# A change to a kernel

A Trainium2 kernel in raw Bass. Each change is traced through the code before it is run; then its result is given, and at the end why.

## The kernel

This version passes the check below. Parts that the changes do not touch are left out, as marked.

~~~python
import concourse.bass as bass
from concourse import mybir
from contextlib import ExitStack
F32 = mybir.dt.float32
F32R = mybir.dt.float32r
U32 = mybir.dt.uint32
ACT = mybir.ActivationFunctionType
ALU = mybir.AluOpType
AXX = mybir.AxisListType.X
B, C, H, W = 8, 128, 56, 56
HW = H * W
ROWS = 8
# ... lines 13 to 44 left out
def rsqrt_vector(e, r, v, tmp, done, d0):
# ... lines 46 to 48 left out
    e.tensor_tensor(tmp, v, r, ALU.mult).then_inc(done, 1)
    e.wait_ge(done, d0 + 2)
    e.tensor_tensor(tmp, tmp, r, ALU.mult).then_inc(done, 1)
    e.wait_ge(done, d0 + 3)
    e.tensor_scalar(tmp, tmp, -0.5, 1.5, ALU.mult, ALU.add).then_inc(done, 1)
    e.wait_ge(done, d0 + 4)
    e.tensor_tensor(r, r, tmp, ALU.mult).then_inc(done, 1)
    e.wait_ge(done, d0 + 5)
def rnn(nc, mk, a, X, bank, A, Bb, gn_tensor, gn_vector, gn_scalar, x1_dram, g_dram, s_gd, s_mvw, passed):
    CH = 2 * COLS
    with ExitStack() as ctx:
        sb, _, sem = mk(ctx)
# ... lines 61 to 67 left out
        ones = sb("ones", [128, 1])
# ... lines 69 to 72 left out
        pin = [sb(f"w_in_{k}", [C, RIN], F32R) for k in ("hi", "lo")]
        pih = [sb(f"w_ih_{k}", [128, NI, RH], F32R) for k in ("hi", "lo")]
        pout = [sb(f"w_out_{k}", [128, NH, C], F32R) for k in ("hi", "lo")]
        xa = sb("xa", [C, 2, COLS])
        xp = [sb(f"xa_{k}", [C, 2, 2, COLS], F32R) for k in ("hi", "lo")]
        tz = sb("tz", [128, 2, NI, CH])
        inp = sb("inp", [128, NI, CH])
        ip = [sb(f"inp_{k}", [128, 2, NI, CH], F32R) for k in ("hi", "lo")]
        h = sb("h", [128, 4, NH, COLS])
        hp = [sb(f"h_{k}", [128, 4, NH, COLS], F32R) for k in ("hi", "lo")]
# ... lines 83 to 87 left out
        s_w = sem("rnn_weights_loaded")
# ... lines 89 to 96 left out
        s_wh, s_ws = sem("weights_hi_ready"), sem("weights_split")
        s_st = sem("x2_piece_stats")
        x2s = sb("x2_stats", [C, B * NBLK * 6])
        s_y, s_yd = sem("y_product"), sem("y_added")
        s_seed, s_mid = sem("start_states"), sem("mid_state_saved")
# ... lines 102 to 149 left out
        def tensor_pair(pe, P, I, q, y=None, more=True, save=False, seeded=None):
# ... lines 151 to 163 left out
        def pre_tanh(act, I, q):
            act.wait_ge(s_pre, I + 3)
            act.wait_ge(s_inp, I + 1)
            for i in range(NI):
                act.activation(tz[:, q, i, :], bank[4 + q][:, i * CH:(i + 1) * CH], ACT.Tanh, bias=b_in[:, i:i + 1])\
                    .then_inc(s_tz, 1)
        def save_gates(act, k, q):
            act.wait_ge(s_gw[q], k * 16 + 16)
            for m in range(NH):
                act.wait_ge(s_gt, (k * 2 + q) * NH + m + 1)
                act.activation(gst[:, q, m, :], bank[m][:, 0:CH], ACT.Copy).then_inc(s_gs, 1)
        def state(act, P, q, tt, Y):
            if Y is not None:
                act.wait_ge(s_sp, Y * 2 + tt + 1)
            for m in range(NH):
                act.wait_ge(s_g, P * 8 + tt * 4 + m + 17)
                act.activation(h[:, 2 * q + tt, m, :], bank[m][:, tt * COLS:(tt + 1) * COLS], ACT.Tanh,
                               bias=bg[:, 0, m:m + 1]).then_inc(s_h, 1)
        def scalar_pair(act, P, I, q, Y=None, more=True, kept=False):
# ... lines 183 to 185 left out
            if kept:
                act.wait_ge(s_mid, 1)
# ... lines 188 to 198 left out
        def normalise(dve, I, q, tok):
            dve.wait_ge(s_xa, I + 1)
            dve.tensor_tensor(xa[:], xcols(tok), A2[:].rearrange("p n s -> p (n s)").unsqueeze(1)
                              .to_broadcast([C, 2, COLS]), ALU.mult).then_inc(s_xm, 1)
            dve.wait_ge(s_xm, I * 3 + 1)
            dve.tensor_tensor(xa[:], xa[:], B2[:].rearrange("p n s -> p (n s)").unsqueeze(1)
                              .to_broadcast([C, 2, COLS]), ALU.add).then_inc(s_xm, 1)
# ... lines 206 to 225 left out
        def vector_pair(dve, P, I, q, tok, y=None, more=2):
# ... lines 227 to 232 left out
        def restore_gates(dve, P, k, q, first=False):
            dve.wait_ge(s_gl[q], k * 16 + 16)
            for m in range(NH):
                dve.wait_ge(s_h, P * 8 + m + 1)
                if first:
# ... lines 238 to 301 left out
        def piece_stats(dve, n, nth, piece, Y0):
            dve.wait_ge(s_yd, nth * (STAT // 2) + (Y0 + STAT // 2 + 2))
            passed(dve)
            dve.bn_stats(x2s[:, bass.ds((n * NBLK + piece) * 6, 6)],
                         X[:, bass.ds(n * HW + piece * STAT, HW)].rearrange("p (s l) -> p s l", l=L)[:, :, 0:STAT])\
                .then_inc(s_st, 1)
# ... lines 308 to 311 left out
        def first_vector(dve):
# ... lines 313 to 323 left out
            with dve.Fori(1, NBLK - W7 - 1) as nth:
                with dve.Fori(0, RS) as r:
                    body(nth * RS + r + WB, True, True)
                    piece_stats(dve, r, nth - 1, nth + (W7 - 1), 0)
                piece_stats(dve, RS, nth - 1, nth + (W7 - 1), 0)
# ... lines 329 to 334 left out
        def second_vector(dve):
            def body(k, first=False):
                P = k * 2 + PM
                restore_gates(dve, P, k, 0, first)
                add_y(dve, P - 1 - PW, 1, L - 2 if first else k * 4 - 2)
# ... lines 340 to 355 left out
            dve.wait_ge(s_st, B * NBLK)
            passed(dve)
        def again_vector(dve, P0, I0, Y0, st0):
# ... lines 359 to 380 left out
            dve.wait_ge(s_st, st0 + B * NBLK)
# ... lines 382 to 385 left out
        with nc.Block() as block:
            @block.sync
            def _(sp):
                for dst, src in ((w_in[:], a["w_in"]), (w_ih[:], a["w_ih"]), (w_hh[:], a["w_hh"]), (w_out[:], a["w_out"]),
                                 (vecs[:, 0:1], a["gamma"]), (vecs[:, 1:2], a["beta"]), (vecs[:, 2:3], a["b_out"]),
                                 (b_in[:], a["b_in"]), (bg[:, 0, :], a["b_ih"]), (bg[:, 1, :], a["b_hh"])):
                    sp.dma_start(dst, src, allow_slow_non_contiguous=True).then_inc(s_w, 16)
# ... lines 393 to 410 left out
                with sp.If(bad > 0):
                    with sp.Fori(0, SEG - 1) as r:
                        sp.wait_ge(s_yd, r * PM + PM + 2)
                        passed(sp)
                        sp.wait_ge(s_st, r * (B * NBLK) + B * NBLK)
# ... lines 416 to 419 left out
            def _(pool):
# ... lines 421 to 428 left out
                pool.memset(ones[:], 1.0).then_inc(s_verp, 1)
                pool.wait_ge(s_w, 16 * NWL)
                for n, (w, parts) in enumerate(((w_in, pin), (w_ih, pih), (w_out, pout))):
                    pool.wait_ge(s_wh, n + 1)
                    pool.tensor_tensor(parts[1][:], w[:], parts[0][:].bitcast(F32), ALU.subtract).then_inc(s_ws, 1)
                pool.wait_ge(s_h, 4 + NH * WARM)
                pool.tensor_copy(mid[:], h[:, 3]).then_inc(s_mid, 1)
# ... lines 436 to 442 left out
            def _(act):
                gn_scalar(act, 0)
                act.wait_ge(s_w, 16 * NWL)
                for w, parts in ((w_in, pin), (w_ih, pih), (w_out, pout)):
                    act.activation(parts[0][:], w[:], ACT.Copy).then_inc(s_wh, 1)
# ... lines 448 to 459 left out
            def _(dve):
# ... lines 461 to 463 left out
                dve.wait_ge(s_w, 16 * NWL)
# ... lines 465 to 469 left out
                link(dve.tensor_tensor(e1[:], A[:], mvi[:, :, 0], ALU.mult))
                link(dve.tensor_tensor(e1[:], e1[:], Bb[:], ALU.add))
                link(dve.tensor_reduce(mu[:, 0:1], e1[:], AXX, ALU.add))
                link(dve.tensor_scalar(mu[:, 0:1], mu[:, 0:1], 1.0 / B, None, ALU.mult))
                link(dve.tensor_scalar(e1[:], e1[:], mu[:, 0:1], None, ALU.subtract))
                link(dve.tensor_tensor(e1[:], e1[:], e1[:], ALU.mult))
                link(dve.tensor_tensor(e2[:], A[:], A[:], ALU.mult))
                link(dve.tensor_tensor(e2[:], e2[:], mvi[:, :, 1], ALU.mult))
                link(dve.tensor_tensor(e2[:], e2[:], e1[:], ALU.add))
                link(dve.tensor_reduce(mu[:, 1:2], e2[:], AXX, ALU.add))
                link(dve.tensor_scalar(mu[:, 1:2], mu[:, 1:2], 1.0 / B, BN_EPS, ALU.mult, ALU.add))
# ... lines 481 to 483 left out
                link(dve.tensor_tensor(mu[:, 2:3], mu[:, 2:3], vecs[:, 0:1], ALU.mult))
                link(dve.tensor_scalar(e1[:], A[:], mu[:, 2:3], None, ALU.mult))
                link(dve.tensor_scalar(e2[:], Bb[:], mu[:, 0:1], mu[:, 2:3], ALU.subtract, ALU.mult))
                link(dve.tensor_scalar(e2[:], e2[:], vecs[:, 1:2], None, ALU.add))
                link(dve.tensor_copy(A2[:], e1[:].unsqueeze(2).to_broadcast([C, B, SEG])))
                link(dve.tensor_copy(B2[:], e2[:].unsqueeze(2).to_broadcast([C, B, SEG])))
# ... lines 490 to 496 left out
                dve.wait_ge(s_mid, 1)
# ... lines 498 to 500 left out
                dve.tensor_tensor(d, d, d, ALU.mult).then_inc(s_ver, 1)
# ... lines 502 to 517 left out
                        dve.tensor_copy(h[:, 3, :, 1:COLS], start[:, :, 0:COLS - 1]).then_inc(s_seed, 1)
                        dve.wait_ge(s_seed, r * 3 + 8)
                        dve.memset(hs[:, 3, :, :, 0:1], 0.0).then_inc(s_seed, 1)
                        dve.wait_ge(s_rel, r * 16 + 16)
                        again_vector(dve, r * PM + PA, r * PM + PM, r * PM + PM, r * (B * NBLK) + B * NBLK)
                for n in range(B):
                    dve.bn_aggr(mvi[:, n, :], x2s[:, n * NBLK * 6:(n + 1) * NBLK * 6]).then_inc(s_mvw, 1)
            @block.tensor
            def _(pe):
                gn_tensor(pe, 0)
                pe.wait_ge(s_w, 16 * NWL)
                pe.wait_ge(s_ws, 3)
                first_tensor(pe)
                second_tensor(pe)
                pe.wait_ge(s_ver, 4)
                pe.wait_ge(s_verp, 1)
                pe.matmul(bank[0][0:1, 0:1], okc[:, 0:1], ones[:], start=True, stop=True).then_inc(s_verp, 1)
                pe.wait_ge(s_flag, 1)
                bad = pe.value_load(flag[0:1, 0:1], min_val=0, max_val=1)
                with pe.If(bad > 0):
                    with pe.Fori(0, SEG - 1) as r:
                        again_tensor(pe, r * PM + PA, r * PM + PM, r * PM + PM, r * 3 + 9)
def split_product(pe, ps, w, x, first, last):
    pe.matmul(ps, w[0], x[0], start=first, stop=False)
    pe.matmul(ps, w[0], x[1], start=False, stop=False)
    return pe.matmul(ps, w[1], x[0], start=False, stop=last)
BORDERS = 4
def zero_border(e, pad, done):
    for edge in (0, H + 1):
        e.memset(pad[:, :, edge, :].bitcast(F32), 0.0).then_inc(done, 1)
    for edge in (0, W + 1):
        e.memset(pad[:, :, 1:1 + H, edge:edge + 1].bitcast(F32), 0.0).then_inc(done, 1)
RB = 14
NRB = H // RB
TW = W // 2
PART = RB * W
PROD = RB * TW
VROWS = RB + 2
VLEN = VROWS * TW
POINTS = (0, 3, 1, 2)
SLOT = {j: i for i, j in enumerate(POINTS)}
ORDER = (1, 2, 0, 3)
def split_points(dve, raw, tmp, u_hi, u_lo, done, d0):
    w = raw.rearrange("p (y x) c -> p y x c", y=3)
    even, both = tmp[:, 0:384].rearrange("p (y c) -> p y c", y=3), tmp[:, 384:1152].rearrange("p (y e c) -> p y e c", y=3, e=2)
    hi, lo = (u[:].rearrange("p (y s) c -> p y s c", y=3) for u in (u_hi, u_lo))
    dve.tensor_tensor(even, w[:, :, 0, :], w[:, :, 2, :], ALU.add).then_inc(done, 1)
    dve.wait_ge(done, d0 + 1)
    dve.tensor_scalar(even, even, 0.5, None, ALU.mult).then_inc(done, 1)
    dve.wait_ge(done, d0 + 2)
    for e, half in enumerate((0.5, -0.5)):
        dve.scalar_tensor_tensor(both[:, :, e, :], w[:, :, 1, :], half, even, ALU.mult, ALU.add).then_inc(done, 1)
    dve.tensor_copy(hi[:, :, 0:2, :], w[:, :, 0:3:2, :]).then_inc(done, 1)
    dve.wait_ge(done, d0 + 4)
    dve.tensor_copy(hi[:, :, 2:4, :], both).then_inc(done, 1)
    dve.wait_ge(done, d0 + 6)
    dve.tensor_tensor(lo[:, :, 0:2, :], w[:, :, 0:3:2, :], hi[:, :, 0:2, :].bitcast(F32), ALU.subtract).then_inc(done, 1)
    dve.tensor_tensor(lo[:, :, 2:4, :], both, hi[:, :, 2:4, :].bitcast(F32), ALU.subtract).then_inc(done, 1)
SPLIT_STEPS = 8
def masked_conv(nc, mk, a, X, bank, A, Bb, gn_tensor, gn_vector, gn_scalar, s_gd, s_bst, s_mvw, image_stats, passed):
    NQ = NRB * B
    with ExitStack() as ctx:
        sb, _, sem = mk(ctx)
        w3 = sb("w3", [C, 9, C])
        w1 = sb("w1", [C, C])
        on, off = sb("on_grid", [C, C]), sb("off_grid", [C, C])
        b2 = sb("b2", [C, C])
        bsum = sb("bsum", [C, 1])
        u_hi, u_lo = sb("u_hi", [C, 12, C], F32R), sb("u_lo", [C, 12, C], F32R)
# ... lines 587 to 599 stand in the diff
            return t[:, 2 * h:2 * h + 2, :]
        with nc.Block() as block:
            @block.sync
            def _(sp):
                for dst, src in ((w3[:], a["w3"]), (w1[:], a["w1"]), (on[:], a["on_grid"]), (off[:], a["off_grid"]),
                                 (b2[:], a["b2"])):
                    sp.dma_start(dst, src).then_inc(s_w, 16)
            @block.gpsimd
            def _(pool):
                def lo(q):
                    for h in range(2):
# ... lines 611 to 630 stand in the diff
                act.wait_ge(s_gd, 2 * GN_DVE)
                def z_block(n, b):
                    if n >= 2:
                        act.wait_ge(s_pt, 2 * NRB * (n - 1))
                    act.activation(z[:, n % 2, 1 + b * RB:1 + (b + 1) * RB, 1:1 + W],
                                   xrows(n * NRB + b).rearrange("p (r c) -> p r c", c=W), ACT.Identity,
                                   bias=Bb[:, n:n + 1], scale=A[:, n:n + 1]).then_inc(s_z, 1)
                def hi(q):
                    if q >= 3:
                        act.wait_ge(s_m, 4 * (q - 2))
# ... lines 641 to 652 stand in the diff
                z_block(0, 2)
# ... lines 654 to 663 stand in the diff
                        z_block(n + 1, b)
            @block.vector
            def _(dve):
                gn_vector(dve, 1)
                dve.wait_ge(s_w, 80)
                dve.tensor_tensor(w3[:], w3[:], on[:].unsqueeze(1).to_broadcast([C, 9, C]), ALU.mult).then_inc(s_wr, 1)
                dve.tensor_tensor(w1[:], w1[:], off[:], ALU.mult).then_inc(s_wr, 1)
                dve.wait_ge(s_wr, 2)
                dve.tensor_tensor(w3[:, 4, :], w3[:, 4, :], w1[:], ALU.add).then_inc(s_wr, 1)
                dve.tensor_reduce(bsum[:], b2[:], AXX, ALU.add).then_inc(s_wr, 1)
                dve.wait_ge(s_wr, 3)
                def points(q):
                    n, b = divmod(q, NRB)
                    dve.wait_ge(s_z, n * NRB + min(b + 1, NRB - 1) + 1)
                    src = z[:, n % 2]
                    d = [src[:, b * RB:b * RB + VROWS, k:k + W:2] for k in range(3)] + \
                        [src[:, b * RB:b * RB + VROWS, 3:3 + W - 1:2]]
                    t = [pts[:, s, :].rearrange("p (r t) -> p r t", t=TW) for s in range(4)]
                    if q:
                        dve.wait_ge(s_lo, 2 * q - 1)
                    dve.tensor_tensor(t[SLOT[0]], d[0], d[2], ALU.subtract)
                    dve.tensor_tensor(t[SLOT[3]], d[1], d[3], ALU.subtract).then_inc(s_pt, 1)
                    if q:
                        dve.wait_ge(s_lo, 2 * q)
                    dve.tensor_tensor(t[SLOT[1]], d[1], d[2], ALU.add)
# ... lines 689 to 711 stand in the diff
                        ins.then_inc(s_bst, 1)
                        image_stats(dve, n, n + B, stats)
                split_points(dve, w3[:], pts[:].rearrange("p s k -> p (s k)"), u_hi, u_lo, s_u, 0)
                dve.wait_ge(s_u, SPLIT_STEPS)
                points(0)
                points(1)
                for q in range(NQ):
                    if q:
                        last_output(q - 1)
# ... lines 721 to 730 stand in the diff
                gn_tensor(pe, 1)
                pe.wait_ge(s_u, SPLIT_STEPS)
# ... lines 733 to 740 stand in the diff
                            at = slice(dy * TW, dy * TW + PROD)
                            ins = split_product(pe, bank[4 * (q % 2) + j][:, 0:PROD], (u_hi[:, k, :], u_lo[:, k, :]),
                                                (v[:, q % 3, 0, SLOT[j], at], v[:, q % 3, 1, SLOT[j], at]), dy == 0, dy == 2)
                        ins.then_inc(s_m, 1)
def conv_pair(nc, mk, a, X, bank, A, Bb, gn_tensor, gn_vector, gn_scalar, xblk, passed, s_gd, out):
    NQ = 2 * NRB * B
    with ExitStack() as ctx:
        sb, _, sem = mk(ctx)
        bnv = sb("bnv", [C, 8])
        sv = sb("sv", [C, 2])
# ... lines 751 to 756 stand in the diff
        pts = sb("points", [C, 4, VLEN])
        v = sb("v_ring", [C, 3, 2, 4, VLEN], F32R)
        y = sb("y_ring", [C, 2, PART])
        s_w, s_z0 = sem("pair_weights_loaded"), sem("pair_pads_zero")
# ... lines 761 to 767 stand in the diff
               for i in range(2)]
        yp = [y[:, i].rearrange("p (k e) -> p k e", e=2) for i in range(2)]
        def block_of(q):
            n, r = divmod(q, 2 * NRB)
            return n, r // NRB, r % NRB
        def nth(q):
            n, _, b = block_of(q)
# ... lines 775 to 793 stand in the diff
            def _(pool):
                def zero(pad):
                    for edge in (0, H + 1):
                        pool.memset(pad[:, edge, :], 0.0).then_inc(s_z0, 1)
                    for edge in (0, W + 1):
                        pool.memset(pad[:, 1:1 + H, edge:edge + 1], 0.0).then_inc(s_z0, 1)
                def lo(q):
                    for h in range(2):
# ... lines 802 to 807 stand in the diff
                pool.wait_ge(s_u, 2 * SPLIT_STEPS)
                zero(mid)
                for q in range(2, NQ):
                    lo(q)
            @block.scalar
            def _(act):
                gn_scalar(act, 2)
                act.wait_ge(s_k, 1)
                act.activation(root[:], tmp[:], ACT.Sqrt).then_inc(s_kr, 1)
                act.wait_ge(s_gd, 3 * GN_DVE)
                def z_block(n, b):
                    if n:
                        act.wait_ge(s_pt, 2 * (2 * NRB * (n - 1) + NRB))
                    act.activation(z[:, 1 + b * RB:1 + (b + 1) * RB, 1:1 + W],
                                   xrows(n, b).rearrange("p (r c) -> p r c", c=W), ACT.Identity,
                                   bias=Bb[:, n:n + 1], scale=A[:, n:n + 1]).then_inc(s_z, 1)
                def hi(q):
                    if q >= 3:
                        act.wait_ge(s_m, 4 * (q - 2))
                    for h in range(2):
# ... lines 828 to 844 stand in the diff
                                       bias=tv[:, 0:1], scale=sv[:, 0:1]).then_inc(s_mid, 1)
                act.wait_ge(s_z0, BORDERS)
                z_block(0, 0)
                z_block(0, 1)
                z_block(0, 2)
                hi(0)
                z_block(0, 3)
                hi(1)
                act.wait_ge(s_k, 10)
                for q in range(NQ):
                    n, r = divmod(q, 2 * NRB)
                    if q == 1:
                        act.wait_ge(s_z0, 2 * BORDERS)
                    if q:
                        finish(q - 1)
                    first(q)
                    if q + 2 < NQ:
# ... lines 862 to 872 stand in the diff
                dve.tensor_tensor(sv[:], root[:], v4[:, :, 0], ALU.mult).then_inc(s_k, 1)
                dve.wait_ge(s_k, 7)
                dve.tensor_tensor(tmp[:], sv[:], v4[:, :, 2], ALU.mult).then_inc(s_k, 1)
                dve.wait_ge(s_k, 8)
# ... lines 877 to 882 stand in the diff
                    dve.wait_ge(ready, n * NRB + min(b + 1, NRB - 1) + 1)
                    d = [src[:, b * RB:b * RB + VROWS, k:k + W:2] for k in range(3)] + \
                        [src[:, b * RB:b * RB + VROWS, 3:3 + W - 1:2]]
                    t = [pts[:, s, :].rearrange("p (r t) -> p r t", t=TW) for s in range(4)]
                    if q:
                        dve.wait_ge(s_lo, 2 * q - 1)
                    dve.tensor_tensor(t[SLOT[0]], d[0], d[2], ALU.subtract)
                    dve.tensor_tensor(t[SLOT[3]], d[1], d[3], ALU.subtract).then_inc(s_pt, 1)
                    if q:
                        dve.wait_ge(s_lo, 2 * q)
                    dve.tensor_tensor(t[SLOT[1]], d[1], d[2], ALU.add)
                    dve.tensor_tensor(t[SLOT[2]], d[2], d[1], ALU.subtract).then_inc(s_pt, 1)
# ... lines 895 to 948 stand in the diff
                            at = slice(dy * TW, dy * TW + PROD)
                            ins = split_product(pe, bank[4 * (q % 2) + j][:, 0:PROD], (u[i][0][:, k, :], u[i][1][:, k, :]),
                                                (v[:, q % 3, 0, SLOT[j], at], v[:, q % 3, 1, SLOT[j], at]), dy == 0, dy == 2)
                        ins.then_inc(s_m, 1)
def program(nc, a, out, last_stage=4):
    root = ExitStack()
    with root:
        def mk(ctx):
            def sb(n, s, d=F32):
                return ctx.enter_context(nc.sbuf_tensor(n, s, d))
            def ps(n, s, d=F32):
                return ctx.enter_context(nc.psum_tensor(n, s, d))
            def sem(n):
                return ctx.enter_context(nc.semaphore(n))
            return sb, ps, sem
        sb, psm, sem = mk(root)
        x_in = a["x"].rearrange("n c h w -> n c (h w)")
        x1_dram = nc.dram_tensor("x1_backup", [B, C, HW], F32, kind="Internal").ap()
        g_dram = nc.dram_tensor("first_gates", [PW, 128, NH * 2 * COLS], F32, kind="Internal").ap()
        v_img = nc.dram_tensor("v_padded", [C, H + 2, W + 2], F32, kind="Internal").ap()
        v_dram = nc.dram_tensor("v_windows", [B * P2, W2, C], F32, kind="Internal").ap()
        s_root = sem("groupnorm_root")
        s_passed = sem("waits_passed")
        s_w4 = sem("group_matrix_loaded")
        X = sb("X", [C, B * HW + L])
        bank = [psm(f"bank{i}", [128, 512]) for i in range(8)]
        t = {k: sb(k, [C, B]) for k in ("gn_gm", "gn_d", "gn_v")}
        t["group4"] = sb("group4", [C, C])
        mv = sb("mv", [C, B, 2])
        A = sb("A", [C, B])
        Bb = sb("Bb", [C, B])
        bn = sb("bn", [C, NBLK, 6])
        mv1 = sb("mv1", [C, 2])
        gm, gd, gv, group4 = t["gn_gm"], t["gn_d"], t["gn_v"], t["group4"]
        s_gd = sem("groupnorm_vector")
        s_gp = sem("groupnorm_tensor")
        s_mv1 = sem("image_aggregated")
        s_bst = sem("block_stats")
        s_mvw = sem("image_stats")
        def passed(e):
            e.sem_inc(s_passed, 1)
        def gn_tensor(e, g):
            e.wait_ge(s_mvw, B * (g + 1))
            e.wait_ge(s_w4, 16)
            e.matmul(bank[7][:, 0:B], group4[:], mv[:, :, 0], start=True, stop=True).then_inc(s_gp, 1)
            e.wait_ge(s_gd, GN_DVE * g + 4)
            e.matmul(bank[7][:, 0:B], group4[:], gv[:], start=True, stop=True).then_inc(s_gp, 1)
        def gn_vector(e, g):
            d0 = GN_DVE * g
            e.wait_ge(s_mvw, B * (g + 1))
            e.wait_ge(s_gp, GN_PE * g + 1)
            e.tensor_copy(gm[:], bank[7][:, 0:B]).then_inc(s_gd, 1)
            e.wait_ge(s_gd, d0 + 1)
            e.tensor_tensor(gd[:], mv[:, :, 0], gm[:], ALU.subtract).then_inc(s_gd, 1)
            e.wait_ge(s_gd, d0 + 2)
            e.tensor_tensor(gv[:], gd[:], gd[:], ALU.mult).then_inc(s_gd, 1)
            e.wait_ge(s_gd, d0 + 3)
            e.tensor_tensor(gv[:], gv[:], mv[:, :, 1], ALU.add).then_inc(s_gd, 1)
            e.wait_ge(s_gp, GN_PE * g + 2)
            e.tensor_scalar(gv[:], bank[7][:, 0:B], GN_EPS, None, ALU.add).then_inc(s_gd, 1)
            e.wait_ge(s_root, g + 1)
            rsqrt_vector(e, A[:], gv[:], gd[:], s_gd, d0 + 5)
            e.scalar_tensor_tensor(Bb[:], gm[:], -1.0, A[:], ALU.mult, ALU.mult).then_inc(s_gd, 1)
            e.wait_ge(s_gd, d0 + 11)
        def gn_scalar(e, g):
            e.wait_ge(s_gd, GN_DVE * g + 5)
            e.activation(A[:], gv[:], ACT.Sqrt).then_inc(s_root, 1)
        def image_stats(e, n, done, stats=bn):
# ... lines 1017 to 1020 left out
            e.tensor_copy(mv[:, bass.ds(n, 1), :], mv1[:].unsqueeze(1)).then_inc(s_mvw, 1)
        def xblk(n, b):
            return X[:, bass.ds(n * HW + b * BLK, BLK)]
        with ExitStack() as c0:
# ... lines 1025 to 1031 left out
            s_w = sem("weights_loaded")
# ... lines 1033 to 1040 left out
            s_wp, s_ws = sem("window_sums_product"), sem("window_sums_ready")
# ... lines 1042 to 1065 left out
            ident = sb("ident", [C, C])
# ... lines 1067 to 1109 left out
            def input_mean(dve, m):
# ... lines 1111 to 1116 left out
                dve.scalar_tensor_tensor(iv, it, it, mi[:, 1:2], ALU.mult, ALU.add).then_inc(s_id, 1)
# ... lines 1118 to 1126 left out
            def input_scale(dve, m):
# ... lines 1128 to 1130 left out
                dve.scalar_tensor_tensor(it, im, -1.0, ir, ALU.mult, ALU.mult).then_inc(s_id, 1)
                dve.tensor_copy(A[:, bass.ds(m, 1)], ir).then_inc(s_id, 1)
# ... lines 1133 to 1141 left out
            with nc.Block() as block:
                @block.sync
                def _(sp):
                    sp.dma_start(group4[:], a["group4"]).then_inc(s_w4, 16)
                    sp.dma_start(X[:, 0:HW], x_in[0]).then_inc(s_ldx[0], 16)
                    for dst, src in ((w_qkv[:], a["w_qkv"]), (w_o[:], a["w_o"]), (lw[:], a["lepe_w"]),
# ... lines 1148 to 1150 left out
                                     (ident[:], a["ident"]),
                                     (vec[:, 5:6], a["b_q"])):
                        sp.dma_start(dst, src, allow_slow_non_contiguous=True).then_inc(s_w, 16)
# ... lines 1154 to 1224 left out
                def _(pool):
                    zero_border(pool, vpad[:].unsqueeze(1), s_padz)
# ... lines 1227 to 1237 left out
                    with pool.Fori(0, B) as n:
# ... lines 1239 to 1248 left out
                        def norm_first(w, par):
                            for i, pairs in enumerate((slice(0, 2), slice(2, 3))):
# ... lines 1251 to 1253 left out
                                pool.tensor_tensor(Pr[:, par, pairs, :], Pr[:, par, pairs, :],
                                                   rden[:, par, pairs].unsqueeze(2).to_broadcast([C, k, KEYS]), ALU.mult)\
# ... lines 1256 to 1269 left out
                def _(act):
                    def evac_act(act, n, b):
# ... lines 1272 to 1274 left out
                        for i in range(2):
                            ins = act.activation(qT[:, b * NWIN:(b + 1) * NWIN, i * W2:(i + 1) * W2],
                                                 bank[4 * par][:, 0:BLK].rearrange("p (w k) -> p w k", k=W2), ACT.Identity,
                                                 bias=bq[:, i:i + 1], scale=eoq[:, i:i + 1])
# ... lines 1279 to 1281 left out
                        act.activation(vst[:, par, 0:3, :], bank[4 * par + 3][:, 0:384].rearrange("p (i c) -> p i c", c=C),
                                       ACT.Copy)
                        act.activation(vst[0:64, par, 3, :], bank[4 * par + 3][0:64, 384:512], ACT.Copy).then_inc(s_V, 1)
# ... lines 1285 to 1287 left out
                    with act.Fori(0, B) as n:
                        act.wait_ge(s_id, n * IN_DVE + IN_DVE)
                        act.wait_ge(s_O, n * P2 + 3)
                        for b in range(NBLK):
# ... lines 1292 to 1295 left out
                            act.activation(xb[:, b % 2, :].rearrange("p (w r c) -> p w r c", r=ROWS, c=WIN), xw,
                                           ACT.Identity, bias=Bb[:, bass.ds(n, 1)], scale=A[:, bass.ds(n, 1)])\
# ... lines 1298 to 1301 left out
                        def exps(w, par):
                            if not isinstance(w, int):
                                act.wait_ge(s_T, n * P2 + w)
                            for j in range(PAIRS):
                                act.wait_ge(s_mx, (n * P2 + w) * PAIRS + j + 2)
                                act.activation(Pr[:, par, j, :], bank[j][:, 0:KEYS], ACT.Exp,
                                               bias=nmx[:, par, j:j + 1], accum_out=den[:, par, j:j + 1])\
                                    .then_inc(s_ex, 1)
                        def turned(w, par):
                            act.wait_ge(s_T, n * P2 + w + 2)
                            act.wait_ge(s_O, n * P2 + w + 2)
                            for i in range(2):
                                act.activation(PT[:, par, i * 512:(i + 1) * 512], bank[4 + i][:], ACT.Copy)\
# ... lines 1315 to 1319 left out
                        for b in range(2):
                            act.wait_ge(s_lp, n * NBLK + b + 2)
                            act.activation(by_row(lp[:, b, :]), bank[7 - b][:, 0:BLK], ACT.Copy).then_inc(s_le, 1)
# ... lines 1323 to 1340 left out
                def _(dve):
# ... lines 1342 to 1345 left out
                    dve.wait_ge(s_w, 16 * NW)
                    dve.tensor_scalar(eoq[:], eo[:], QSCALE, None, ALU.mult).then_inc(s_cst, 1)
                    dve.tensor_scalar(b64[:], vec[:, 0:2], float(W2), None, ALU.mult).then_inc(s_cst, 1)
                    dve.tensor_tensor(w_tap[:], eye[:].unsqueeze(1).to_broadcast([STACK, 3 * STRIPS, STRIP]),
                                      lw[:].unsqueeze(2).to_broadcast([STACK, 3 * STRIPS, STRIP]), ALU.mult).then_inc(s_cst, 1)
                    dve.wait_ge(s_cst, 1)
                    dve.tensor_scalar(bq[:], eoq[:], vec[:, 5:6], None, ALU.mult).then_inc(s_bq, 1)
# ... lines 1353 to 1360 left out
                    def image(n, more):
# ... lines 1362 to 1375 left out
                        for i, sums in enumerate((qs, ks)):
                            dve.wait_ge(s_wp, n * 2 + 2)
                            dve.tensor_scalar(sums[:], bank[0][:, i * P2:(i + 1) * P2], b64[:, i:i + 1], None, ALU.add)\
                                .then_inc(s_ws, 1)
                        dve.wait_ge(s_lg, n + 1)
                        dve.tensor_scalar(lg[:], bank[1][0:P2, 0:P2], QSCALE / (W2 * W2), None, ALU.mult).then_inc(s_tk, 1)
# ... lines 1382 to 1405 left out
                        def second(w):
                            dve.wait_ge(s_om, n * P2 + w + 1)
                            at = slice(w % NWIN * W2, (w % NWIN + 1) * W2)
                            dve.scalar_tensor_tensor(oT[:, w // NWIN % 2, at], bank[6][:, W2:2 * W2], eo[:, 1:2],
                                                     oh[:], ALU.mult, ALU.add).then_inc(s_o, 1)
                        def attended(w):
# ... lines 1412 to 1416 left out
                            dve.scalar_tensor_tensor(oh[:], bank[6][:, 0:W2], eo[:, 0:1], lp[:, w // NWIN % 2, at],
                                                     ALU.mult, ALU.add).then_inc(s_om, 1)
# ... lines 1419 to 1439 left out
                        for w in range(P2):
# ... lines 1441 to 1448 left out
                            dve.tensor_scalar(Pr[:, par, 3, :], Pr[:, par, 3, :], rden[:, par, 3:4], None, ALU.mult)\
# ... lines 1450 to 1462 left out
                def _(pe):
# ... lines 1464 to 1470 left out
                    def image(n, more):
# ... lines 1472 to 1524 left out
                        pe.wait_ge(s_ws, n * 2 + 2)
# ... lines 1526 to 1536 left out
                        def turn(w, par):
                            pe.wait_ge(s_nF, (n * P2 + w) * 2 + 1)
                            pe.wait_ge(s_Tc, (n * P2 + w) * 2 + 1)
                            for j in range(PAIRS):
# ... lines 1541 to 1544 left out
                                for c in range(2):
                                    ins = pe.transpose(bank[4 + j // 2][:, (j % 2 * 2 + c) * C:(j % 2 * 2 + c + 1) * C],
                                                       Pr[:, par, j, c * C:(c + 1) * C], ident[:])
# ... lines 1548 to 1595 left out
        if last_stage > 1:
            rnn(nc, mk, {**a, "_mv": mv}, X, bank, A, Bb, gn_tensor, gn_vector, gn_scalar, x1_dram, g_dram, s_gd, s_mvw, passed)
        if last_stage > 2:
            masked_conv(nc, mk, a, X, bank, A, Bb, gn_tensor, gn_vector, gn_scalar, s_gd, s_bst, s_mvw, image_stats, passed)
        if last_stage > 3:
            conv_pair(nc, mk, a, X, bank, A, Bb, gn_tensor, gn_vector, gn_scalar, xblk, passed, s_gd, out)
        else:
            with nc.semaphore("stored") as s_st, nc.Block() as block:
                @block.sync
                def _(sp):
                    sp.dma_start(out.rearrange("n c h w -> c n (h w)"),
                                 X[:, 0:B * HW].rearrange("p (n k) -> p n k", n=B)).then_inc(s_st, 16)
                    sp.wait_ge(s_st, 16)
LAST_STAGE = 4
def kernel(**inputs):
# ... lines 1611 to 1618 left out
    laid = {
# ... lines 1620 to 1640 left out
        "c1": i["L3_conv_w1"].transpose(1, 2, 3, 0).reshape(128, 9, 128),
        "c2": i["L3_conv_w2"].transpose(1, 2, 3, 0).reshape(128, 9, 128),
# ... lines 1643 to 1646 left out
        "ident": np.eye(128, dtype=np.float32),
# ... lines 1648 to 1652 left out
        "ones": np.full((128, 1), one),
# ... lines 1654 to 1664 left out
~~~

## The check

Each version is built for the chip and then run in the instruction-level simulator with its race detector on. The run must end, and the outputs must be finite and agree with the reference within bounds. A version can fail by a data race, a semaphore race, a deadlock, NaN or inf, wrong values, a read of memory that it has not written, or a refusal by the build. The simulator fills memory that was never written with NaN and refuses most reads of bytes that still belong to an earlier tile.

## Change 1, to the kernel above

~~~diff
--- before.py
+++ after.py
@@ -587,13 +587,11 @@
         z = sb("z_pads", [C, 2, H + 2, W + 2])
         pts = sb("conv_points", [C, 4, VLEN])
         v = sb("conv_v_ring", [C, 3, 2, 4, VLEN], F32R)
-        y = sb("conv_y_ring", [C, 2, PART])
         stats = sb("part_stats", [C, 2 * NRB, 6])
         s_w, s_wr, s_u = sem("conv_weights_loaded"), sem("conv_weights_masked"), sem("conv_points_split")
         s_z0, s_z = sem("pad_zero"), sem("conv_z_ready")
         s_pt, s_hi, s_lo = sem("conv_points_ready"), sem("conv_points_hi_ready"), sem("conv_points_lo_ready")
-        s_m, s_s1, s_e, s_x = sem("conv_products_ready"), sem("conv_first_product_copied"), sem("conv_outputs_formed"), sem("conv_x_added")
-        yp = [y[:, i].rearrange("p (k e) -> p k e", e=2) for i in range(2)]
+        s_m, s_e = sem("conv_products_ready"), sem("conv_outputs_added")
         def xrows(q):
             return X[:, q * PART:(q + 1) * PART]
         def halves(t, h):
@@ -611,20 +609,13 @@
                         pool.wait_ge(s_hi, 2 * q + h + 1)
                         pool.tensor_tensor(halves(v[:, q % 3, 1], h), halves(pts, h),
                                            halves(v[:, q % 3, 0], h).bitcast(F32), ALU.subtract).then_inc(s_lo, 1)
-                def add_x(q):
-                    pool.wait_ge(s_e, 4 * q + 4)
-                    pool.tensor_tensor(xrows(q), y[:, q % 2], xrows(q), ALU.add).then_inc(s_x, 1)
                 for u in range(2):
                     for edge in (0, H + 1):
                         pool.memset(z[:, u, edge, :], 0.0).then_inc(s_z0, 1)
                     for edge in (0, W + 1):
                         pool.memset(z[:, u, 1:1 + H, edge:edge + 1], 0.0).then_inc(s_z0, 1)
-                lo(0)
-                lo(1)
                 for q in range(NQ):
-                    if q + 2 < NQ:
-                        lo(q + 2)
-                    add_x(q)
+                    lo(q)
             @block.scalar
             def _(act):
                 gn_scalar(act, 1)
@@ -641,12 +632,6 @@
                     for h in range(2):
                         act.wait_ge(s_pt, 2 * q + h + 1)
                         act.activation(halves(v[:, q % 3, 0], h), halves(pts, h), ACT.Copy).then_inc(s_hi, 1)
-                def first(q):
-                    act.wait_ge(s_m, 4 * q + 1)
-                    if q >= 2:
-                        act.wait_ge(s_x, q - 1)
-                    act.activation(yp[q % 2][:, :, 1], bank[4 * (q % 2) + 1][:, 0:PROD], ACT.Identity, bias=bsum[:])\
-                        .then_inc(s_s1, 1)
                 act.wait_ge(s_z0, 2 * BORDERS)
                 z_block(0, 0)
                 z_block(0, 1)
@@ -654,10 +639,8 @@
                 hi(0)
                 z_block(0, 3)
                 hi(1)
-                act.wait_ge(s_wr, 4)
                 for q in range(NQ):
                     n, b = divmod(q, NRB)
-                    first(q)
                     if q + 2 < NQ:
                         hi(q + 2)
                     if n + 1 < B:
@@ -689,23 +672,27 @@
                     dve.tensor_tensor(t[SLOT[2]], d[2], d[1], ALU.subtract).then_inc(s_pt, 1)
                 def outputs(q):
                     ps = [bank[4 * (q % 2) + j][:, 0:PROD] for j in range(4)]
-                    e, o_ = yp[q % 2][:, :, 0], yp[q % 2][:, :, 1]
-                    dve.wait_ge(s_s1, q + 1)
+                    e, o_ = (xrows(q).rearrange("p (k e) -> p k e", e=2)[:, :, i] for i in range(2))
+                    dve.wait_ge(s_m, 4 * q + 1)
+                    dve.scalar_tensor_tensor(o_, ps[1], bsum[:], o_, ALU.add, ALU.add).then_inc(s_e, 1)
+                    dve.scalar_tensor_tensor(e, ps[1], bsum[:], e, ALU.add, ALU.add).then_inc(s_e, 1)
                     dve.wait_ge(s_m, 4 * q + 2)
-                    dve.tensor_tensor(e, ps[2], o_, ALU.add).then_inc(s_e, 1)
+                    dve.wait_ge(s_e, 6 * q + 1)
                     dve.scalar_tensor_tensor(o_, ps[2], -1.0, o_, ALU.mult, ALU.add).then_inc(s_e, 1)
+                    dve.wait_ge(s_e, 6 * q + 2)
+                    dve.tensor_tensor(e, ps[2], e, ALU.add).then_inc(s_e, 1)
                     dve.wait_ge(s_m, 4 * q + 3)
-                    dve.wait_ge(s_e, 4 * q + 1)
+                    dve.wait_ge(s_e, 6 * q + 4)
                     dve.tensor_tensor(e, ps[0], e, ALU.add).then_inc(s_e, 1)
                 def last_output(q):
-                    o_ = yp[q % 2][:, :, 1]
+                    o_ = xrows(q).rearrange("p (k e) -> p k e", e=2)[:, :, 1]
                     dve.wait_ge(s_m, 4 * q + 4)
-                    dve.wait_ge(s_e, 4 * q + 3)
+                    dve.wait_ge(s_e, 6 * q + 5)
                     dve.scalar_tensor_tensor(o_, bank[4 * (q % 2) + 3][:, 0:PROD], -1.0, o_, ALU.mult, ALU.add)\
                         .then_inc(s_e, 1)
                 def part_stats(q):
                     n, b = divmod(q, NRB)
-                    dve.wait_ge(s_x, q + 1)
+                    dve.wait_ge(s_e, 6 * q + 6)
                     for h in range(2):
                         ins = dve.bn_stats(stats[:, 2 * b + h, :], X[:, q * PART + h * PROD:q * PART + (h + 1) * PROD])
                     if b == NRB - 1:
@@ -721,10 +708,9 @@
                     if q + 2 < NQ:
                         points(q + 2)
                     outputs(q)
-                    if q >= 2:
-                        part_stats(q - 2)
+                    if q:
+                        part_stats(q - 1)
                 last_output(NQ - 1)
-                part_stats(NQ - 2)
                 part_stats(NQ - 1)
             @block.tensor
             def _(pe):
@@ -733,8 +719,7 @@
                 for q in range(NQ):
                     pe.wait_ge(s_lo, 2 * q + 2)
                     if q >= 2:
-                        pe.wait_ge(s_s1, q - 1)
-                        pe.wait_ge(s_e, 4 * (q - 1))
+                        pe.wait_ge(s_e, 6 * (q - 1))
                     for j in ORDER:
                         for dy in range(3):
                             k = dy * 4 + SLOT[j]
@@ -751,6 +736,7 @@
         tv = sb("tv", [C, 2])
         tb = sb("tb", [C, B])
         root, tmp = sb("root", [C, 2]), sb("tmp", [C, 2])
+        ones, diag = sb("ones_square", [C, C]), sb("scale_diagonal", [C, C])
         u = [[sb(f"u{i}_{k}", [C, 12, C], F32R) for k in ("hi", "lo")] for i in (1, 2)]
         z = sb("z_pad", [C, H + 2, W + 2])
         mid = sb("mid_pad", [C, H + 2, W + 2])
@@ -761,7 +747,8 @@
         s_k, s_kr, s_u = sem("pair_bn_steps"), sem("pair_bn_root"), sem("pair_points_split")
         s_z, s_pt, s_hi, s_lo = sem("z_ready"), sem("points_ready"), sem("points_hi_ready"), sem("points_lo_ready")
         s_m, s_s1, s_e = sem("products_ready"), sem("first_product_copied"), sem("outputs_formed")
-        s_mid, s_sc, s_f, s_st = sem("mid_ready"), sem("output_scaled"), sem("x_added"), sem("stored")
+        s_mid, s_f, s_st = sem("mid_ready"), sem("x_added"), sem("stored")
+        s_dg, s_sr, s_ws = sem("scale_diagonal_ready"), sem("scale_row_product"), sem("second_weights_scaled")
         o = out.rearrange("n c h w -> n c (h w)")
         v4 = bnv[:].rearrange("p (j q) -> p j q", j=2)
         raw = [mid[:].rearrange("p r c -> p (r c)")[:, i * 1152:(i + 1) * 1152].rearrange("p (k c) -> p k c", k=9)
@@ -775,19 +762,22 @@
             return n * NRB + b
         def xrows(n, b):
             return X[:, n * HW + b * PART:n * HW + (b + 1) * PART]
+        def formed(q):
+            n, i, b = block_of(q)
+            return n * 10 * NRB + (4 * NRB + 6 * b if i else 4 * b)
         def halves(t, h):
             return t[:, 2 * h:2 * h + 2, :]
         with nc.Block() as block:
             @block.sync
             def _(sp):
-                for dst, src in ((raw[0], a["c1"]), (raw[1], a["c2"])) + tuple(
+                for dst, src in ((raw[0], a["c1"]), (raw[1], a["c2"]), (diag[:], a["ident"])) + tuple(
                         (bnv[:, i:i + 1], a[k]) for i, k in enumerate(("g1", "h1", "m1", "v1", "g2", "h2", "m2", "v2"))):
                     sp.dma_start(dst, src, allow_slow_non_contiguous=True).then_inc(s_w, 16)
                 for n in range(B - 1):
-                    sp.wait_ge(s_f, 2 * NRB * (n + 1))
+                    sp.wait_ge(s_f, NRB * (n + 1))
                     sp.dma_start(o[n], X[:, n * HW:(n + 1) * HW]).then_inc(s_st, 16)
                 for b in range(NRB):
-                    sp.wait_ge(s_f, 2 * (NRB * (B - 1) + b + 1))
+                    sp.wait_ge(s_f, NRB * (B - 1) + b + 1)
                     sp.dma_start(o[B - 1][:, b * PART:(b + 1) * PART], xrows(B - 1, b)).then_inc(s_st, 16)
                 sp.wait_ge(s_st, 16 * (B - 1 + NRB))
             @block.gpsimd
@@ -802,6 +792,7 @@
                         pool.wait_ge(s_hi, 2 * q + h + 1)
                         pool.tensor_tensor(halves(v[:, q % 3, 1], h), halves(pts, h),
                                            halves(v[:, q % 3, 0], h).bitcast(F32), ALU.subtract).then_inc(s_lo, 1)
+                pool.memset(ones[:], 1.0).then_inc(s_dg, 1)
                 zero(z)
                 lo(0)
                 lo(1)
@@ -828,17 +819,19 @@
                         act.wait_ge(s_pt, 2 * q + h + 1)
                         act.activation(halves(v[:, q % 3, 0], h), halves(pts, h), ACT.Copy).then_inc(s_hi, 1)
                 def first(q):
-                    act.wait_ge(s_m, 4 * q + 1)
                     if q >= 2 and block_of(q - 2)[1]:
-                        act.wait_ge(s_f, 2 * nth(q - 2) + 2)
-                    act.activation(yp[q % 2][:, :, 1], bank[4 * (q % 2) + 1][:, 0:PROD], ACT.Copy).then_inc(s_s1, 1)
+                        act.wait_ge(s_f, nth(q - 2) + 1)
+                    n, i, b = block_of(q)
+                    if i:
+                        act.activation(y[:, q % 2], xrows(n, b), ACT.Identity, bias=tb[:, n:n + 1], scale=A[:, n:n + 1])\
+                            .then_inc(s_s1, 1)
+                    else:
+                        act.wait_ge(s_m, 4 * q + 1)
+                        act.activation(yp[q % 2][:, :, 1], bank[4 * (q % 2) + 1][:, 0:PROD], ACT.Copy).then_inc(s_s1, 1)
                 def finish(q):
                     n, i, b = block_of(q)
-                    act.wait_ge(s_e, 4 * q + 4)
-                    if i:
-                        act.activation(y[:, q % 2], y[:, q % 2], ACT.Identity, bias=tb[:, n:n + 1], scale=sv[:, 1:2])\
-                            .then_inc(s_sc, 1)
-                    else:
+                    if not i:
+                        act.wait_ge(s_e, formed(q) + 4)
                         act.wait_ge(s_pt, 4 * NRB * n)
                         act.activation(mid[:, 1 + b * RB:1 + (b + 1) * RB, 1:1 + W],
                                        y[:, q % 2].rearrange("p (r c) -> p r c", c=W), ACT.Relu,
@@ -862,11 +855,10 @@
                         hi(q + 2)
                     if 3 <= r < 3 + NRB and n + 1 < B:
                         z_block(n + 1, r - 3)
-                finish(NQ - 1)
             @block.vector
             def _(dve):
                 gn_vector(dve, 2)
-                dve.wait_ge(s_w, 160)
+                dve.wait_ge(s_w, 176)
                 dve.tensor_scalar(tmp[:], v4[:, :, 3], BN_EPS, None, ALU.add).then_inc(s_k, 1)
                 dve.wait_ge(s_kr, 1)
                 rsqrt_vector(dve, root[:], tmp[:], sv[:], s_k, 1)
@@ -877,6 +869,7 @@
                 dve.tensor_tensor(tv[:], v4[:, :, 1], tmp[:], ALU.subtract).then_inc(s_k, 1)
                 dve.wait_ge(s_k, 9)
                 dve.tensor_scalar(tb[:], Bb[:], tv[:, 1:2], None, ALU.add).then_inc(s_k, 1)
+                dve.tensor_scalar(diag[:], diag[:], sv[:, 1:2], None, ALU.mult).then_inc(s_dg, 1)
                 def points(q):
                     n, i, b = block_of(q)
                     src, ready = ((z, s_z), (mid, s_mid))[i]
@@ -895,54 +888,68 @@
                 def outputs(q):
                     ps = [bank[4 * (q % 2) + j][:, 0:PROD] for j in range(4)]
                     e, o_ = yp[q % 2][:, :, 0], yp[q % 2][:, :, 1]
+                    e0 = formed(q)
                     dve.wait_ge(s_s1, q + 1)
-                    dve.wait_ge(s_m, 4 * q + 2)
-                    dve.tensor_tensor(e, ps[2], o_, ALU.add).then_inc(s_e, 1)
-                    dve.scalar_tensor_tensor(o_, ps[2], -1.0, o_, ALU.mult, ALU.add).then_inc(s_e, 1)
+                    if block_of(q)[1]:
+                        dve.wait_ge(s_m, 4 * q + 1)
+                        dve.tensor_tensor(o_, ps[1], o_, ALU.add).then_inc(s_e, 1)
+                        dve.tensor_tensor(e, ps[1], e, ALU.add).then_inc(s_e, 1)
+                        dve.wait_ge(s_m, 4 * q + 2)
+                        dve.wait_ge(s_e, e0 + 1)
+                        dve.scalar_tensor_tensor(o_, ps[2], -1.0, o_, ALU.mult, ALU.add).then_inc(s_e, 1)
+                        dve.wait_ge(s_e, e0 + 2)
+                        dve.tensor_tensor(e, ps[2], e, ALU.add).then_inc(s_e, 1)
+                    else:
+                        dve.wait_ge(s_m, 4 * q + 2)
+                        dve.tensor_tensor(e, ps[2], o_, ALU.add).then_inc(s_e, 1)
+                        dve.scalar_tensor_tensor(o_, ps[2], -1.0, o_, ALU.mult, ALU.add).then_inc(s_e, 1)
                     dve.wait_ge(s_m, 4 * q + 3)
-                    dve.wait_ge(s_e, 4 * q + 1)
+                    dve.wait_ge(s_e, formed(q + 1) - 2)
                     dve.tensor_tensor(e, ps[0], e, ALU.add).then_inc(s_e, 1)
                 def last_output(q):
                     o_ = yp[q % 2][:, :, 1]
                     dve.wait_ge(s_m, 4 * q + 4)
-                    dve.wait_ge(s_e, 4 * q + 3)
+                    dve.wait_ge(s_e, formed(q + 1) - 1)
                     dve.scalar_tensor_tensor(o_, bank[4 * (q % 2) + 3][:, 0:PROD], -1.0, o_, ALU.mult, ALU.add)\
                         .then_inc(s_e, 1)
                 def add_x(q):
                     n, _, b = block_of(q)
-                    dve.wait_ge(s_sc, nth(q) + 1)
-                    dve.scalar_tensor_tensor(y[:, q % 2], xrows(n, b), A[:, n:n + 1], y[:, q % 2], ALU.mult, ALU.add)\
-                        .then_inc(s_f, 1)
-                    dve.wait_ge(s_f, 2 * nth(q) + 1)
+                    dve.wait_ge(s_e, formed(q + 1))
                     dve.scalar_tensor_tensor(xrows(n, b), y[:, q % 2], 0.0, xrows(n, b), ALU.max, ALU.add).then_inc(s_f, 1)
                 split_points(dve, raw[0], pts[:].rearrange("p s k -> p (s k)"), u[0][0], u[0][1], s_u, 0)
                 dve.wait_ge(s_u, SPLIT_STEPS)
                 points(0)
                 points(1)
+                dve.wait_ge(s_sr, 1)
+                dve.tensor_tensor(raw[1], raw[1], bank[6][:, 0:C].unsqueeze(1).to_broadcast([C, 9, C]), ALU.mult)\
+                    .then_inc(s_ws, 1)
+                dve.wait_ge(s_ws, 1)
                 split_points(dve, raw[1], raw[0].rearrange("p k c -> p (k c)"), u[1][0], u[1][1], s_u, SPLIT_STEPS)
                 for q in range(NQ):
                     if q:
                         last_output(q - 1)
-                    if q >= 2 and block_of(q - 2)[1]:
-                        add_x(q - 2)
+                        if block_of(q - 1)[1]:
+                            add_x(q - 1)
                     if q + 2 < NQ:
                         points(q + 2)
                     outputs(q)
                 last_output(NQ - 1)
-                add_x(NQ - 2)
                 add_x(NQ - 1)
             @block.tensor
             def _(pe):
                 gn_tensor(pe, 2)
+                pe.wait_ge(s_dg, 2)
+                pe.matmul(bank[6][:, 0:C], ones[:], diag[:], start=True, stop=True).then_inc(s_sr, 1)
                 pe.wait_ge(s_u, SPLIT_STEPS)
                 for q in range(NQ):
                     i = block_of(q)[1]
+                    if q == 1:
+                        pe.wait_ge(s_ws, 1)
                     if q == NRB:
                         pe.wait_ge(s_u, 2 * SPLIT_STEPS)
                     pe.wait_ge(s_lo, 2 * q + 2)
                     if q >= 2:
-                        pe.wait_ge(s_s1, q - 1)
-                        pe.wait_ge(s_e, 4 * (q - 1))
+                        pe.wait_ge(s_e, formed(q - 1))
                     for j in ORDER:
                         for dy in range(3):
                             k = dy * 4 + SLOT[j]
~~~

### Trace

1. Diff in order.
 - masked_conv allocations: `conv_y_ring`, `s_s1`, `s_x` and `yp` go; `s_e` is renamed.
 - Pool: `add_x` goes; the loop becomes `lo(q)` for every q.
 - ACT: `first` and the `s_wr` 4 wait go.
 - DVE: `outputs`, `last_output` and `part_stats` work in place on X with six `s_e` steps per q.
 - PE: one wait, `6 * (q - 1)`.
 - conv_pair: new `ones`, `diag`, `s_dg`, `s_sr`, `s_ws` and `formed`; `s_sc` goes.
 - sync: one more load (`ident`), and `s_f` counts halve.
 - ACT: `first` presets y to A*X+tb for the second convolution; `finish` keeps only the Relu case.
 - DVE: scales `diag`, scales `raw[1]` by bank 6, has six-step outputs for i=1 and a one-step `add_x`.
 - PE: the ones-by-diagonal matmul into bank 6.

2. masked_conv arithmetic. Old: odd = m1+bsum-m2-m3 and even = m1+bsum+m2+m0, then X added. New: o_ = X+bsum+m1, then -m2, then -m3; e = X+bsum+m1, then +m2, then +m0. The sums match. `xrows(q)` holds 784 elements, so `(k e)` gives k=392 = PROD.

3. `s_e` counts for q=0: o1→1, e1→2, o2→3, e2→4, e3→5, last o→6. o2 waits 1, e2 waits 2, e3 waits 4, the last waits 5, stats wait 6. For q=5 the base is 30 and the offsets repeat; q=31 ends at 192. All increments come from DVE, each covered before its dependent read.

4. Does the removed `act.wait_ge(s_wr, 4)` leave `bsum` unprotected? DVE now reads it, having waited only `s_wr` 3, while the reduce makes 4. The Trainium skill's VectorE page says a same-engine read after write is not safe by DRAIN alone and needs a semaphore or an intervening DVE op. Here `split_points` and `points` stand between, and `dve.wait_ge(s_u, SPLIT_STEPS)` waits on increments of DVE instructions queued after the reduce. The strict FIFO queue and that wait close it. The passing code leans on the same property where `t[SLOT[0]]` carries no increment and the next op's `s_pt` covers it.

5. Could X be overwritten before ACT reads it for z? `points(q)` waits `s_z` ≥ n*4+min(b+1,3)+1. For q=0 that is 2, for q=3 it is 4, for q=31 it is 32. Thus z_block q is complete before `outputs(q)`, which DVE issues later. `z_block(n+1, b)` reads other blocks of X, which are written only after their own `points`.

6. PE reuse of banks: at q=2 it waits `s_e` 6, all six steps of q=0; at q=31, 180 = all through q=29. ACT no longer reads these banks, so dropping `s_s1` loses nothing. Bank 1 is read at `s_m` 4q+1, when PE has moved to bank 2 (ORDER 1,2,0,3), so no bank conflict arises.

7. Pacing without `first` and `add_x`. `hi(q)` still waits `s_m` 4(q-2), freeing v slot q-3; `lo` follows `s_hi`. At iteration 2 ACT needs `points(4)`, which needs z blocks 0 and 1 of image 1, placed at iterations 0 and 1. At iteration 3 `points(5)` needs three blocks, placed by iteration 2. No cycle appears. `part_stats(q-1)` waits 6q, supplied by `last_output(q-1)` earlier in that iteration.

8. conv_pair space. X: 25088 floats = 100352 B plus L. L is not printed; 448 is a plausible value, giving 102144. u: 24576. z and mid: 26912. pts: 7168. v: 43008. y: 6272. Subtotal 210080. Root small tensors: about 912 (960 with rounding); pair vectors 96 (192 rounded); new squares 1024. With rounding of z and mid the total is about 212288. The Trainium skill's SBUF page gives roughly 208 KiB usable, 212992 B. It fits by a few hundred bytes, with L assumed; a narrow margin, not a shown overflow.

9. Loads: 11 transfers × 16 = 176, matching the wait. `a["ident"]` is a 128×128 entry of `laid`. `diag` is then scaled by `sv[:, 1:2]`, formed by `s_k` 7 and waited on. `ones` is memset by Pool before `zero(z)`. `s_dg` gets one increment from each of two engines, and the only wait asks for 2, so both are required.

10. The matmul gives out[m, j] = sum over k of diag[k, j] = sv[j]. `raw[1]` is (in, tap, out), so the last-axis broadcast scales output channels, as wanted. DVE has one PSUM input. `s_sr` precedes the read; PE waits `s_ws` before q=1, the first user of bank 6; gn uses bank 7. `split_points` waits `s_ws`. Pool's `zero(mid)` waits `s_u` 16, so the raw weights outlive their use.

11. Can that wait deadlock? DVE reaches `s_sr` after `points(1)`, which needs `lo(0)`, `hi(0)` and z blocks; Pool's memset and `zero(z)` have no new wait. PE's matmul needs only `s_dg` after gn. Everything drains.

12. `formed`: q=0..3 give 0,4,8,12; q=4..7 give 16,22,28,34; q=8 gives 40; q=64 gives 320. `formed(q+1)-2` is +2 for i=0 and +4 for i=1; `-1` gives +3 and +5. `add_x(q)` waits the full count. PE at q=6 waits `formed(5)`=22, all of q=4. For i=0, ACT's read of bank 1 is inside that count because DVE waits `s_s1`.

13. y reuse: `first(6)` waits `s_f` 1, `add_x(4)`, issued in DVE iteration 5. `first(4)` follows ACT's own `finish(2)`, which waited `formed(2)+4`=12, and `finish(3)`, whose wait for 16 covers `finish(2)`'s read, since DVE's `points(5)` had waited `s_mid` 3 before that count. `first(8)` waits `s_f` 3 for q=6, nth 2. For i=1, DVE reads y after `s_s1` q+1. X is read by `first(q)` before `add_x(q)` overwrites it, through the same `s_s1`.

14. Values and stores: y = A*X+tb+scaled conv, then max 0 plus X, as before. Stores wait `s_f` 4(n+1) and 28+b+1; the total is 32, one per `add_x`. Removing `finish(NQ-1)` drops nothing, since q=63 has i=1.

15. No fault is established. The riskiest accesses are `bsum` on DVE, closed by `dve.wait_ge(s_u, SPLIT_STEPS)`, and bank 6, closed by `pe.wait_ge(s_ws, 1)`. The remaining doubt is the narrow SBUF margin with L unseen. A pass is forecast.

Verdict before the run: it passes the check (chance of passing: 85 in 100).

### Result

The version passed the check. It also gave the right result on a Trainium2 chip.

## Why change 1 passed

A near version failed with a data race:

~~~text
PsumBankConflict: PSUM bank conflict (core 0): PE WRITE(bank6) and the earlier DVE READ(bank6) both use PSUM bank 6, partitions 0-31, and nothing orders them: the earlier instruction is DVE instruction #5635 and engine PE is only synchronized with DVE instructions through #5634.
Prior Instruction I-19109 : DVE TensorTensor wait:S[scale_row_product]>=1 out=[dt.float32@mid_pad_set+1152:[[3364, 128], [1, 1152]]] in=[dt.float32@mid_pad_set+1152:[[3364, 128], [1, 1152]], dt.float32@bank6_set:[[512, 128], [0, 9], [1, 128]]] op=AluOpType.mult  update:S[second_weights_scaled]++1
[cut]
~~~

From that version to this one:

~~~diff
--- before.py
+++ after.py
@@ -944,4 +944,6 @@
                 for q in range(NQ):
                     i = block_of(q)[1]
+                    if q == 1:
+                        pe.wait_ge(s_ws, 1)
                     if q == NRB:
                         pe.wait_ge(s_u, 2 * SPLIT_STEPS)
~~~

The change makes DVE read `bank[6][:, 0:C]` while scaling `raw[1]`, whereas bank 6 is also an ordinary product bank: at q=1, j=2, `bank[4 * (q % 2) + j]` is bank 6. PE must not write it until that read ends.

The q=1 wait `s_lo` ≥ 4 proves only that `points(1)` has been split. DVE issues the multiply directly after `points(1)`, so that wait cannot cover it. `pe.wait_ge(s_u, 2 * SPLIT_STEPS)` comes only at q = NRB = 4. The line that orders it is `pe.wait_ge(s_ws, 1)` at q=1, since the multiply itself increments `s_ws`.

The near version lacks exactly that wait. Its message names the multiply (I-19109, updating `second_weights_scaled`) against a PE write of bank 6, with PE synchronised through #5634 and the read at #5635. #5634 is likely the last instruction of `points(1)`. The message names the rule: one PSUM bank and partitions, two engines, nothing ordering them. The Trainium skill's PSUM page adds that such an overlap on the chip raises an error instead of stalling; the near version on a chip is not run.

The in-place sums in masked_conv hold through the six `s_e` steps per q and PE's `6 * (q - 1)`.

The trace in hindsight. The forecast was right. Step 10 decided it: PE waits on `s_ws` before q=1, the first product use of bank 6, and the near version's message confirms that this wait is what holds. The recount agrees: 11 loads give 176, `formed` gives 0, 4, 8, 12, 16, 22, 28, 34, 40 and ends at 320, and `s_f` ends at 32.



Step 8 rested on a guess, L = 448, since L is not printed; the build's acceptance settles that the space suffices, though not the margin of a few hundred bytes. The run also settles the `bsum` doubt of step 4 for the simulator, and the right result on a chip agrees.

To carry over. When a change borrows a PSUM bank from a rotating set for a one-off product, find the first later PE write to that bank and check that a wait before it covers the borrowed read itself, not merely the instruction issued just before it.
